# A change to a kernel

A Trainium2 kernel in raw Bass. Each change is traced through the code before it is run; then its result is given, and at the end why.

## The inputs

From the reference program:

~~~python
kernel_name = 'mk_gnn_preln_d4_gnn_r16_e114c2'
~~~

The reference program's inputs, by name, type and shape:

~~~text
x: float32 [6250, 128]
src: int32 [100000]
dst: int32 [100000]
edge_attr_128: float32 [100000, 128]
edge_attr_3: float32 [100000, 3]
edge_weight: float32 [100000]
L0_gnn_W_self: float32 [128, 128]
L0_gnn_W_neigh: float32 [128, 128]
L0_gnn_bias: float32 [128]
L1_gnn_W1: float32 [128, 128]
L1_gnn_b1: float32 [128]
L1_gnn_W2: float32 [128, 128]
L1_gnn_b2: float32 [128]
L1_gnn_W3: float32 [128, 128]
L1_gnn_b3: float32 [128]
L2_gnn_W_agg: float32 [3, 128, 128]
L2_gnn_W_root: float32 [3, 128, 128]
L2_gnn_b: float32 [3, 128]
L3_gnn_W1: float32 [128, 128]
L3_gnn_as1: float32 [128]
L3_gnn_ad1: float32 [128]
L3_gnn_We1: float32 [3, 128]
L3_gnn_ae1: float32 [128]
L3_gnn_b1: float32 [128]
L3_gnn_g1: float32 [128]
L3_gnn_be1: float32 [128]
L3_gnn_W2: float32 [128, 128]
L3_gnn_as2: float32 [128]
L3_gnn_ad2: float32 [128]
L3_gnn_We2: float32 [3, 128]
L3_gnn_ae2: float32 [128]
L3_gnn_b2: float32 [128]
L3_gnn_g2: float32 [128]
L3_gnn_be2: float32 [128]
L3_gnn_W3: float32 [128, 128]
L3_gnn_as3: float32 [128]
L3_gnn_ad3: float32 [128]
L3_gnn_We3: float32 [3, 128]
L3_gnn_ae3: float32 [128]
L3_gnn_b3: float32 [128]
L3_gnn_g3: float32 [128]
L3_gnn_be3: float32 [128]
~~~

## The kernel

This version passes the check below. Parts that the changes do not touch are left out, as marked.

~~~python
from contextlib import ExitStack
import numpy as np
import concourse.bass as bass
from concourse import mybir
ALU = mybir.AluOpType
ACT = mybir.ActivationFunctionType
F32 = mybir.dt.float32
I32 = mybir.dt.int32
BF16 = mybir.dt.bfloat16
AX = mybir.AxisListType
P = 128
N, E, D = 6250, 100000, 128
NT = -(-N // P)
NPAD = NT * P
NLAST = N - (NT - 1) * P
CH = 7
NCH = NT // CH
CW = CH * D
ET = 784
EPAD = ET * P
HT = 8
BT = 2 * HT
ITERS = ET // BT
BE = BT * P
HE = HT * P
BODY_HALVES = 2 * ITERS
TB = 112
NB = ET // TB
ACCW = 6400
SROWS = E - (P - 1) * ET
BIGPOS = float(1 << 20)
HUGE = 1.0e30
LN2 = 0.6931471805599453
R_MAX = 5.0
DELTA = R_MAX / (D - 1)
COEFF = -0.5 / (DELTA * DELTA)
EPS = 1e-5
MAGIC = 12582912.0
K = 8
NG = ET // HT
SG = 30
FG = NG - SG
GROUP_WORDS = HT * D
SCATTER_AFTER = 8
SAGE = (0, 2, 3, 4)
GAT = (5, 6, 7)
def build(nc, a, out):
    ds = bass.ds
    with ExitStack() as ctx:
        def sb(name, shape, dt=F32):
            return ctx.enter_context(nc.sbuf_tensor(name, shape, dt))
        def sem(name):
            return ctx.enter_context(nc.semaphore(name))
        def sems(name, n):
            return [sem(f"{name}{i}") for i in range(n)]
        def dram(name, shape, dt=F32):
            return nc.dram_tensor(name, shape, dt, kind="Internal").ap()
        table = [dram("table0", (NPAD, D)), dram("table1", (NPAD, D))]
        seg_rows = dram("seg_rows", (NPAD, D))
        flats = dram("flats", (4, EPAD))
        flat_bf = dram("flat_bf", (10, EPAD), BF16)
        prod_rows = dram("prod_rows", (EPAD, D))
        first_of_tile = dram("first_of_tile", (ET,), I32)
        node_table = dram("node_table", (NPAD, 4))
        at_first = dram("at_first", (EPAD, 2))
        at_last = dram("at_last", (EPAD, 2))
        staged = dram("staged", (P, SG * GROUP_WORDS))
        al_flat = dram("al_flat", (EPAD,))
        ex_flat = dram("ex_flat", (EPAD,))
        X = sb("X", [P, NT * D])
        H = sb("H", [P, ACCW])
        G = sb("G", [P, NT * D])
        T = sb("T", [P, NT * D])
        acc = sb("acc", [P, ACCW])
        rows = sb("rows", [P, BT, D])
        onehot = sb("onehot", [P, BT, D])
        meta_buf = sb("meta_buf", [P, BT * 3])
        iota_coli = sb("iota_coli", [P, 1], I32)
        src_t = sb("src_t", [P, ET], I32)
        srchi_t = sb("srchi_t", [P, ET])
        loc_t = sb("loc_t", [P, ET])
        als_bf = sb("als_bf", [P, 3 * NT], BF16)
        ex_t = sb("ex_t", [P, ET])
        als_t = sb("als_t", [P, ET])
        same_s = sb("same_s", [P, ET])
        last_s = sb("last_s", [P, ET])
        seg0_row = sb("seg0_row", [1, ET], I32)
        vecs = sb("vecs", [P, 20 * D])
        mats = sb("mats", [P, 14 * D])
        iota_row = sb("iota_row", [P, D])
        iota_col = sb("iota_col", [P, 1])
        iota_int = sb("iota_int", [P, D], I32)
        ident = sb("ident", [P, P])
        before = sb("before", [P, P])
        ones = sb("ones", [P, P])
        ones_bf = sb("ones_bf", [3, P], BF16)
        pick_keep = sb("pick_keep", [6, P], BF16)
        pick_start = sb("pick_start", [6, P], BF16)
        rowmask = sb("rowmask", [P, 1])
        node_info = sb("node_info", [P, NT * 4])
# ... lines 101 to 114 left out
        PS = ctx.enter_context(nc.psum_tensor("PS", [P, 8 * 512], F32))
        iota_ps = PS[:, 8 * 512 - D:8 * 512]
        def bank(b, w=512):
            return PS[:, b * 512:b * 512 + w]
        X3 = X[:].rearrange("p (t f) -> p t f", f=D)
        G3 = G[:].rearrange("p (t f) -> p t f", f=D)
# ... lines 121 to 123 left out
        stage_in, stage_mid = stage[:, 0:CW], stage[:, 1024:1024 + CW]
        stage_out = rows[:].rearrange("p a b -> p (a b)")[:, 0:CW]
        macc = H[0:3, :]
        meta_t = G[:, 0:3 * ET]
        def scan_tmp(buf, i):
            return buf[:, i * ET:(i + 1) * ET]
        def vec(i):
            return vecs[:, i * D:(i + 1) * D]
        def vec_nodes(i, tiles=NT):
            return vec(i).unsqueeze(1).broadcast_to([P, tiles, D])
        def mat(i):
            return mats[:, i * D:(i + 1) * D]
        VEC = ["L0_gnn_bias", "L1_gnn_b3", "L2_0", "L2_1", "L2_2"]
        for l in (1, 2, 3):
# ... lines 138 to 141 left out
        MAT = ["ws_raw", "wn_raw", "ws", "wn", "W1", "W2", "W3", "agg0", "agg1", "agg2",
# ... lines 143 to 150 left out
        V = {n: i for i, n in enumerate(VEC)}
        M = {n: i for i, n in enumerate(MAT)}
# ... lines 153 to 158 left out
        def wide(buf, i):
            return buf[:, i * BE:(i + 1) * BE]
        rbf, lnp = wide(H, 0), wide(H, 1)
        attr = wide(G, 1)
        msg0 = wide(G, 2)
# ... lines 164 to 168 left out
        def real(i):
            return not isinstance(i, int) or 0 <= i < ITERS
        def wait(eng, semaphore, count):
            if not isinstance(count, int) or count > 0:
                eng.wait_ge(semaphore, count)
        def half(buf, h):
            return buf[:, h * BE // 2:(h + 1) * BE // 2]
        def banks(h):
            return PS[:, h * 1024:(h + 1) * 1024]
        dist_row = sb("dist_row", [3, BE], BF16)
        cut_row = sb("cut_row", [6, BE], BF16)
# ... lines 180 to 191 left out
        HALF_PI, NEGC, ASUM, VV, AMEAN, ALLSAME, NOLAST, PENALL, EPSC, TOTAL = 0, 1, 2, 5, 14, 17, 18, 19, 20, 21
        AMN, EDGE, THIRTY = 22, 25, 40
        def col(i, n=1):
            return cols[:, i:i + n]
        Gs = [scan_tmp(G, i) for i in range(8)]
        Hs = [scan_tmp(H, i) for i in range(4)]
# ... lines 198 to 221 left out
        flats_ready = sem("flats_ready")
        flats_stored = sem("flats_stored")
        blocks_loaded = sem("blocks_loaded")
        seg0_ready = sem("seg0_ready")
        seg0_stored = sem("seg0_stored")
        seg0_loaded = sem("seg0_loaded")
        loc_ready = sem("loc_ready")
        tiles_turned = sem("tiles_turned")
        tiles_copied = sem("tiles_copied")
        tiles_ready = sem("tiles_ready")
        info_turned = sem("info_turned")
        info_ready = sem("info_ready")
        info_scattered = sem("info_scattered")
        info_loaded = sem("info_loaded")
        info_cols = sem("info_cols")
        h_ready = sem("h_ready")
        h_chunks = sem("h_chunks")
        table_stored = sem("table_stored")
        p_staged = sem("p_staged")
        p_turned = sem("p_turned")
        p_copied = sem("p_copied")
        p_product = sem("p_product")
        p_done = sem("p_done")
        gathered = sems("gathered", 2)
        onehot_ready = sems("onehot_ready", 2)
        multiplied = sems("multiplied", 2)
        added = sems("added", 2)
        meta_staged = sems("meta_staged", 2)
        meta_added = sems("meta_added", 2)
        c_staged = sem("c_staged")
        c_product = sem("c_product")
        c_copied = sem("c_copied")
        c_stored = sem("c_stored")
        node_rows = sems("node_rows", NCH)
        dist_in = sems("dist_in", 2)
        cut_in_row = sems("cut_in_row", 2)
        attr_in = sems("attr_in", 2)
        dist_bc = sem("dist_bc")
        squared = sem("squared")
        rbf_ready = sem("rbf_ready")
        z_ready = sems("z_ready", 2)
        clamped = sems("clamped", 2)
        exp_done = sems("exp_done", 2)
        ln_done = sems("ln_done", 2)
        soft_ready = sems("soft_ready", 2)
        msg_ready = sem("msg_ready")
        msg_turned = sem("msg_turned")
        msgf_ready = sem("msgf_ready")
        keep_bc = sem("keep_bc")
# ... lines 271 to 275 left out
        scan_copied = sem("scan_copied")
        prod_stored = sems("prod_stored", 2)
        ln_in = sem("ln_in")
        ln_out = sem("ln_out")
# ... lines 280 to 285 left out
        attr_again = sem("attr_again")
        staged_out = sems("staged_out", 2)
        back_in = sems("back_in", 2)
        lo_in = sems("lo_in", 2)
        lo_bc = sems("lo_bc", 2)
        lo_hot = sems("lo_hot", 2)
        al_rows = sems("al_rows", 2)
        al_done = sems("al_done", 2)
        turn_out = sem("turn_out")
        turn_blk = sem("turn_blk")
# ... lines 296 to 304 left out
        exp_in = sem("exp_in")
        exp_out = sem("exp_out")
        ex_stored = sem("ex_stored")
        ex_loaded = sem("ex_loaded")
        ex_turned = sem("ex_turned")
        self_in = sem("self_in")
        self_out = sem("self_out")
        carry_in_ready = sem("carry_in_ready")
        carry_rows = sem("carry_rows")
        carry_scanned = sem("carry_scanned")
        carry_cols_out = sem("carry_cols_out")
        out_ready = sem("out_ready")
        out_stored = sem("out_stored")
        by_chunks = {1: 0, 3: NCH, 4: 2 * NCH, 5: 3 * NCH, 6: 4 * NCH, 7: 5 * NCH}
        whole_inputs = {0: 1, 2: 2}
        table_parts = np.cumsum([1, NCH, 1] + 5 * [NCH]).tolist()
        turn = {k: k - (k > 1) for k in range(K)}
        def taken(c):
            if c < 2 * SG:
                return (c // 2, True) if c % 2 else (SG + c // 2, False)
            return c, False
        step_of = {taken(c)[0]: c for c in range(NG)}
        def multiplied_by(k, c):
            return multiplied[c % 2], c // 2 + 1 + turn[k] * ITERS
        def gathered_by(k, g):
            return gathered[g % 2], (g // 2 + 1) * (16 * HT) + k * (ITERS * 16 * HT)
        def staged_by(l, g):
            return staged_out[g % 2], 16 * (g // 2 + 1 + l * SG // 2)
        def hold(eng):
            eng.nop(nofuse=True)
        def stepper(eng, own):
            count = {}
            def step(ins, s=own):
                count[s] = count.get(s, 0) + 1
                ins.then_inc(s, 1)
                eng.wait_ge(s, count[s])
            return step
        ctx.enter_context(nc.allow_non_contiguous_dma(reason="a few hundred single words at the start"))
        block = ctx.enter_context(nc.Block())
        @block.sync
        def _(sp):
            sp.wait_ge(pads_set, 1)
            sent = []
            def load(dst, src):
                sp.dma_start(dst, src).then_inc(loads, 16)
                sent.append(1)
            head_e = (P - 1) * ET
            for dst, name in ((dst_i, "dst"), (src_i, "src"), (ew, "edge_weight")):
                load(dst[0:P - 1, :], a[name][0:head_e].rearrange("(p j) -> p j", j=ET))
                load(dst[P - 1:P, 0:SROWS], a[name][head_e:E].unsqueeze(0))
# ... lines 355 to 391 left out
            def distances(i, h):
                wait(sp, dist_bc, i * 2 + h - 1)
                sp.dma_start(half(dist_row, h), flat_bf[0:3, ds(i * BE + h * HE, HE)]).then_inc(dist_in[h], 16)
            def attributes(i, h):
                wait(sp, msg_ready, i * 2 + h - 1)
                e = i * BE + h * HE
                tiles = HT if not isinstance(i, int) else min(HT, (E - e) // P)
                sp.dma_start(half(attr, h)[:, 0:tiles * D].rearrange("p (t f) -> p t f", f=D),
                             a["edge_attr_128"][ds(e, tiles * P), :].rearrange("(t p) f -> p t f", p=P))\
                    .then_inc(attr_in[h], 16)
                if tiles < HT:
                    e += tiles * P
                    sp.dma_start(half(attr, h)[0:E - e, tiles * D:(tiles + 1) * D], a["edge_attr_128"][e:E, :])\
                        .then_inc(attr_in[h], 16)
            def store_products(i, h):
                if real(i):
                    sp.wait_ge(scan_copied, i * 2 + h + 1)
                    sp.dma_start(prod_rows[ds(i * BE + h * HE, HE), :].rearrange("(t p) f -> p t f", p=P),
                                 half(scan_rows, h).rearrange("p (t f) -> p t f", f=D)).then_inc(prod_stored[h], 16)
            def product_transfers(i):
                for h in range(2):
                    attributes(i, h)
                    if real(i + 1):
                        distances(i + 1, h)
                    store_products(i - 2 + h, 1 - h)
                    wait(sp, start_bc, i * 2 + h - 1)
                    sp.dma_start(half(cut_row, h), flat_bf[3:9, ds(i * BE + h * HE, HE)]).then_inc(cut_in_row[h], 16)
            def store_chunk(k, c, rows3):
                sp.dma_start(table[k % 2][c * CH * P:(c + 1) * CH * P, :].rearrange("(t p) f -> p t f", p=P),
                             rows3[:, c * CH:(c + 1) * CH, :]).then_inc(table_stored, 16)
            for k in range(K):
# ... lines 423 to 435 left out
                    def take_back(g):
                        sp.wait_ge(*staged_by(l, g))
                        if g >= 2:
                            sp.wait_ge(*multiplied_by(k, step_of[g - 2]))
                        sp.dma_start(back[:, g % 2 * GROUP_WORDS:(g % 2 + 1) * GROUP_WORDS],
                                     staged[:, g * GROUP_WORDS:(g + 1) * GROUP_WORDS]).then_inc(back_in[g % 2], 16)
# ... lines 442 to 463 left out
                else:
                    sp.wait_ge(h_ready, whole_inputs[k])
                    sp.dma_start(table[k % 2].rearrange("(t p) f -> p t f", p=P), H3).then_inc(table_stored, 16)
                if k == 1:
                    for h in range(2):
                        distances(0, h)
                    for i in range(2):
                        product_transfers(i)
                    with sp.Fori(2, ITERS - 1) as i:
                        product_transfers(i)
                    product_transfers(ITERS - 1)
                    for m in range(BODY_HALVES - 3, BODY_HALVES):
                        store_products(m // 2, m % 2)
                    continue
                with sp.Fori(0, NCH) as i:
                    sp.wait_ge(c_copied, i + 1 + turn[k] * NCH)
                    sp.dma_start(seg_rows[ds(i * (CH * P), CH * P), :].rearrange("(t p) f -> p t f", p=P),
                                 stage_out.rearrange("p (t f) -> p t f", f=D)).then_inc(c_stored, 16)
# ... lines 482 to 488 left out
                             X3[:, c * CH:last_tile, :]).then_inc(out_stored, 16)
            sp.dma_start(out[(NT - 1) * P:N, :], X3[0:NLAST, NT - 1, :]).then_inc(out_stored, 16)
            sp.wait_ge(out_stored, 16 * (NCH + 1))
        @block.gpsimd
        def _(pool):
            step = stepper(pool, consts)
            step(pool.iota(iota_int[:], pattern=[[1, D]], base=0, channel_multiplier=0))
            step(pool.iota(iota_coli[:], pattern=[[0, 1]], base=0, channel_multiplier=1))
            step(pool.iota(ids_int[:], pattern=[[P, NT]], base=0, channel_multiplier=1))
            step(pool.iota(pos_i, pattern=[[P, ET]], base=0, channel_multiplier=1))
            step(pool.memset(ones[:], 1.0))
            step(pool.memset(ident[:], 0.0))
            step(pool.affine_select(out=ident[:], in_=ident[:], compare_op=ALU.not_equal, fill=1.0, base=0,
                                    pattern=[[-1, P]], channel_multiplier=1))
            step(pool.affine_select(out=before[:], in_=ones[:], compare_op=ALU.is_gt, fill=0.0, base=0,
                                    pattern=[[1, P]], channel_multiplier=-1))
            step(pool.affine_select(out=rowmask[:], in_=ones[:, 0:1], compare_op=ALU.is_gt, fill=0.0, base=NLAST,
                                    pattern=[[0, 1]], channel_multiplier=-1))
            def at(idx):
                return bass.IndirectOffsetOnAxis(idx, 0)
            for k in range(K):
                pool.wait_ge(table_stored, 16 * table_parts[k])
                def gathers(i, h):
                    if k == 1:
                        wait(pool, msg_ready, i * 2 + h - 1)
                    else:
                        wait(pool, multiplied[h], i + turn[k] * ITERS)
                    for j in range(h * HT, (h + 1) * HT):
                        t = i * BT + j
                        pool.indirect_dma_start(rows[:, j, :], None, table[k % 2], at(src_t[:, t:t + 1]))\
                            .then_inc(gathered[h], 16)
                def scatter_firsts(l):
                    pool.wait_ge(first_in, l + 1)
                    for t in range(NT):
                        pool.indirect_dma_start(at_first, at(firstpos[:, t:t + 1]), nd[:, 2 * t:2 * t + 2], None,
                                                bounds_check=EPAD - 1, oob_is_err=False).then_inc(first_sc, 16)
                def group(l, g):
                    if g == SCATTER_AFTER:
                        scatter_firsts(l)
                    if g < 2:
                        pool.wait_ge(multiplied[g], turn[k] * ITERS)
                    elif g < SG + 2:
                        pool.wait_ge(*staged_by(l, g - 2))
                    else:
                        pool.wait_ge(*multiplied_by(k, step_of[g - 2]))
                    for j in range(HT):
                        t = g * HT + j
                        pool.indirect_dma_start(rows[:, g % 2 * HT + j, :], None, table[k % 2], at(src_t[:, t:t + 1]))\
                            .then_inc(gathered[g % 2], 16)
                if k == 0:
                    pool.wait_ge(tiles_ready, 1)
                if k in GAT:
                    l = k - 5
                    for g in range(NG):
                        group(l, g)
# ... lines 544 to 547 left out
                if k == 0:
                    pool.wait_ge(info_ready, 1)
                    for t in range(NT):
                        pool.indirect_dma_start(node_table, at(cmap[:, t:t + 1]), node_info[:, 4 * t:4 * t + 4], None,
                                                bounds_check=NPAD - 1, oob_is_err=False).then_inc(info_scattered, 16)
                    pool.wait_ge(info_cols, 1)
                if k in GAT:
                    pool.wait_ge(last_st, 16 * (l + 1))
                    pool.wait_ge(last_fill, l + 1)
                    for t in range(NT):
                        pool.indirect_dma_start(nd[:, 2 * t:2 * t + 2], None, at_last, at(lastpos[:, t:t + 1]),
                                                bounds_check=EPAD - 1, oob_is_err=False).then_inc(last_ga, 16)
                if k == 1:
                    for h in range(2):
                        pool.wait_ge(prod_stored[h], 16 * ITERS)
                    for t in range(NT):
                        pool.indirect_dma_start(acc[:, t * D:(t + 1) * D], None, prod_rows, at(lastpos[:, t:t + 1]),
                                                bounds_check=EPAD - 1, oob_is_err=False).then_inc(node_rows[t // CH], 16)
                    continue
                for t in range(NT):
                    if t == 0 or (t + 1) % CH == 0:
                        pool.wait_ge(c_stored, 16 * min(NCH, (t + 1) // CH + 1) + turn[k] * (NCH * 16))
                    pool.indirect_dma_start(G3[:, t, :], None, seg_rows, at(cmap[:, t:t + 1])).then_inc(node_rows[t // CH], 16)
        @block.scalar
        def _(s):
# ... lines 573 to 577 left out
            def sqrt(scale, src, dst):
                nonlocal n_sqrt
                n_sqrt += 1
                s.wait_ge(var_ready, n_sqrt)
                nc.scalar.activation(dst, src, ACT.Sqrt, bias=col(EPSC), scale=scale).then_inc(std_ready, 1)
            def stage_turned(k, c):
                s.wait_ge(p_turned, c + 1 + k * NCH)
                wait(s, p_product, c + k * NCH)
                hold(s)
                nc.scalar.activation(stage_mid, PS[:, 0:CW], ACT.Copy).then_inc(p_copied, 1)
            def stage_chunks(k):
                s.wait_ge(c_product, turn[k] * NCH)
                for c in range(NCH):
                    if k == 5:
                        sqrt(1.0 / D, stat1[:, c * CH:(c + 1) * CH], stat1[:, c * CH:(c + 1) * CH])
                    s.wait_ge(h_chunks, by_chunks[k] + c + 1)
                    s.wait_ge(p_turned, c + k * NCH)
                    nc.scalar.activation(stage_in, H[:, c * CW:(c + 1) * CW], ACT.Copy).then_inc(p_staged, 1)
                    stage_turned(k, c)
            def stage_rows(k):
                s.wait_ge(h_ready, whole_inputs[k])
                with s.Fori(0, NCH) as i:
                    s.wait_ge(p_turned, i + k * NCH)
                    hold(s)
                    nc.scalar.activation(stage_in, H[:, ds(i * CW, CW)], ACT.Copy).then_inc(p_staged, 1)
                    stage_turned(k, i)
            def stage_products():
                for c in range(NCH):
                    s.wait_ge(node_rows[c], 2 * CH * 16)
                    s.wait_ge(p_turned, c + NCH)
                    nc.scalar.activation(stage_in, acc[:, c * CW:(c + 1) * CW], ACT.Copy).then_inc(p_staged, 1)
                    stage_turned(1, c)
            def stage_segments(k):
                for h in range(2):
                    s.wait_ge(added[h], (turn[k] + 1) * (ITERS * HT))
                with s.Fori(0, NCH) as i:
                    s.wait_ge(c_product, i + turn[k] * NCH)
                    hold(s)
                    nc.scalar.activation(stage_in, acc[:, ds(i * CW, CW)], ACT.Copy).then_inc(c_staged, 1)
            def product_slot(i, h):
                i0, m0 = i + 1, (i + 1) * 2 + h
                i1, h1 = (i + 1, 0) if h else (i, 1)
                m1 = i1 * 2 + h1
                if real(i0):
                    s.wait_ge(dist_bc, m0 + 1)
                    wait(s, z_ready[1], m0 - 1)
                    hold(s)
                    nc.scalar.activation(half(rbf, h), banks(h), ACT.Square, bias=col(NEGC)).then_inc(squared, 1)
                scan_copy(*((i, 0) if h else (i - 1, 1)))
                if real(i0):
                    s.wait_ge(squared, m0 + 1)
                    nc.scalar.activation(half(rbf, h), half(rbf, h), ACT.Exp, scale=COEFF).then_inc(rbf_ready, 1)
                if real(i1):
                    s.wait_ge(z_ready[1], m1 + 1)
                    s.wait_ge(soft_ready[0], m1 + 1)
                    logarithm(1, h1, m1)
                if real(i0):
                    s.wait_ge(z_ready[0], m0 + 1)
                    wait(s, soft_ready[1], m0 - 1)
                    logarithm(0, h, m0)
            def logarithm(n, h, m):
                hold(s)
                nc.scalar.activation(half(lnp, h), banks(h), ACT.Relu, bias=bias_cols[:, 2 + n:3 + n], scale=-1.0)\
                    .then_inc(clamped[n], 1)
                s.wait_ge(clamped[n], m + 1)
                nc.scalar.activation(half(lnp, h), half(lnp, h), ACT.Exp, bias=col(THIRTY), scale=-1.0)\
                    .then_inc(exp_done[n], 1)
                s.wait_ge(exp_done[n], m + 1)
                nc.scalar.activation(half(lnp, h), half(lnp, h), ACT.Ln, bias=1.0).then_inc(ln_done[n], 1)
            def scan_copy(i, h):
                if real(i):
                    s.wait_ge(scan_turned, i * 2 + h + 1)
                    wait(s, prod_stored[h], i * 16)
                    hold(s)
                    nc.scalar.activation(half(scan_rows, h), banks(2 + h), ACT.Copy).then_inc(scan_copied, 1)
            for k in range(K):
                if k in (0, 2):
# ... lines 655 to 662 left out
                if k == 0:
                    s.wait_ge(tiles_ready, 1)
                    with s.Fori(0, ITERS) as i:
                        for h in range(2):
                            s.wait_ge(multiplied[h], i + turn[0] * ITERS)
                            hold(s)
                            nc.scalar.activation(meta_buf[:, h * HT * 3:(h + 1) * HT * 3],
# ... lines 670 to 708 left out
        def _(pe):
# ... lines 710 to 715 left out
            mm(PS[:, 512:513], mat(M["W2"]), ones[:, 0:1], start=True, stop=True)
            mm(PS[:, 1024:1025], before[:], col(TOTAL), start=True, stop=True)
            mm(PS[:, 1536:1539], ones[:], col(ASUM, 3), start=True, stop=True).then_inc(pre_out, 1)
            pe.wait_ge(blocks_loaded, 64)
# ... lines 720 to 728 left out
            def chunk_product(k, i):
                pe.wait_ge(p_staged, i + 1 + k * NCH)
                wait(pe, p_copied, i + k * NCH)
                for j in range(CH):
                    last = tr(PS[:, j * D:(j + 1) * D], stage_in[:, j * D:(j + 1) * D], ident[:])
                last.then_inc(p_turned, 1)
                pe.wait_ge(p_copied, i + 1 + k * NCH)
                wait(pe, p_done, i + k * NCH)
                for j in range(CH):
                    turned_rows = stage_mid[:, j * D:(j + 1) * D]
                    last = mm(PS[:, 1024 + j * D:1024 + (j + 1) * D], turned_rows, row_matrix[k], start=True, stop=True)
                    if k in GAT:
                        o = 2048 + (i * CH + j) * 2
                        last = mm(PS[:, o:o + 2], turned_rows, gat_a[:, 2 * (k - 5):2 * (k - 4)], start=True, stop=True)
                last.then_inc(p_product, 1)
            def rows_product(k):
                if k in GAT:
                    for i in range(NCH):
                        chunk_product(k, i)
                else:
                    with pe.Fori(0, NCH) as i:
                        chunk_product(k, i)
            def segment_product(k):
                with pe.Fori(0, NCH) as i:
                    pe.wait_ge(c_staged, i + 1 + turn[k] * NCH)
                    pe.wait_ge(c_copied, i + turn[k] * NCH)
                    for j in range(CH):
                        last = mm(PS[:, 1024 + j * D:1024 + (j + 1) * D], stage_in[:, j * D:(j + 1) * D],
                                  seg_matrix[k], start=True, stop=True)
                    last.then_inc(c_product, 1)
            def edge_pass(k):
                with pe.Fori(0, ITERS) as i:
                    for h in range(2):
                        pe.wait_ge(gathered[h], (i + 1) * (16 * HT) + k * (ITERS * 16 * HT))
                        pe.wait_ge(onehot_ready[h], i + 1 + turn[k] * ITERS)
                        pe.wait_ge(added[h], i * HT + turn[k] * (ITERS * HT))
                        if k == 0:
                            pe.wait_ge(meta_staged[h], i + 1)
                            pe.wait_ge(meta_added[h], i * HT)
                        for j in range(HT):
                            o, r = h * 1024 + j * D, h * HT + j
                            last = mm(PS[:, o:o + D], rows[:, r, :], onehot[:, r, :], start=True, stop=True)
                            if k == 0:
                                last = mm(PS[0:3, 2048 + o:2048 + o + D], meta_buf[:, 3 * r:3 * r + 3],
                                          onehot[:, r, :], start=True, stop=True)
                        last.then_inc(multiplied[h], 1)
            def weighted_pass(k):
                for c in range(NG):
                    g, is_staged = taken(c)
                    h = c % 2
                    if is_staged:
                        pe.wait_ge(back_in[g % 2], 16 * (g // 2 + 1 + (k - 5) * SG // 2))
                        block = back[:, g % 2 * GROUP_WORDS:(g % 2 + 1) * GROUP_WORDS]
                    else:
                        pe.wait_ge(*gathered_by(k, g))
                        block = rows[:, g % 2 * HT:(g % 2 + 1) * HT, :].rearrange("p a b -> p (a b)")
                    pe.wait_ge(onehot_ready[h], c // 2 + 1 + turn[k] * ITERS)
                    pe.wait_ge(added[h], (c // 2) * HT + turn[k] * (ITERS * HT))
                    for j in range(HT):
                        o = h * 1024 + j * D
# ... lines 789 to 791 left out
            def filter_step(n, i, h):
                if real(i):
                    pe.wait_ge(soft_ready[0] if n else rbf_ready, i * 2 + h + 1)
                    for q in (2 * h, 2 * h + 1):
                        last = mm(bank(q), mat(M["W2" if n else "W1"]), rbf[:, q * 512:(q + 1) * 512],
                                  start=True, stop=True)
                    last.then_inc(z_ready[n], 1)
            def spread_distances(i, h):
                if real(i):
                    pe.wait_ge(dist_in[h], (i + 1) * 16)
                    wait(pe, soft_ready[1], i * 2 + h - 1)
                    for q in (2 * h, 2 * h + 1):
                        last = mm(bank(q), ones_bf[:], dist_row[:, q * 512:(q + 1) * 512], start=True, stop=True)
                    last.then_inc(dist_bc, 1)
            def turn_messages(i, h):
                if real(i):
                    pe.wait_ge(msg_ready, i * 2 + h + 1)
                    wait(pe, scan_copied, i * 2 + h - 1)
                    for j in range(h * HT, (h + 1) * HT):
                        last = tr(PS[:, 2048 + j * D:2048 + (j + 1) * D], msg0[:, j * D:(j + 1) * D], ident[:])
                    last.then_inc(msg_turned, 1)
            def spread_cutoffs(i, h, pick, after, done):
                if real(i):
                    pe.wait_ge(cut_in_row[h], (i + 1) * 16)
                    pe.wait_ge(after, i * 2 + h + 1)
                    for q in (2 * h, 2 * h + 1):
                        last = mm(bank(4 + q), pick[:], cut_row[:, q * 512:(q + 1) * 512], start=True, stop=True)
                    last.then_inc(done, 1)
            def turn_scans(i, h):
                if real(i):
                    pe.wait_ge(scanned, i * 2 + h + 1)
                    for j in range(h * HT, (h + 1) * HT):
                        last = tr(PS[:, 2048 + j * D:2048 + (j + 1) * D], prod[:, j * D:(j + 1) * D], ident[:])
                    last.then_inc(scan_turned, 1)
            def product_slot(i, h):
                filter_step(1, *((i + 1, 0) if h else (i, 1)))
                spread_cutoffs(i, h, pick_keep, msgf_ready, keep_bc)
                filter_step(0, i + 1, h)
                spread_cutoffs(i, h, pick_start, keep_ready, start_bc)
                turn_messages(*((i + 1, 0) if h else (i, 1)))
                spread_distances(*((i + 2, 0) if h else (i + 1, 1)))
                turn_scans(i, h)
            n_carry = 0
            def carries(n):
                nonlocal n_carry
                for _ in range(n):
                    n_carry += 1
                    pe.wait_ge(carry_in_ready, n_carry)
                    tr(PS[0:1, 3072:3072 + P], carry_cols[:, 0:1], ident[:])
                    tr(PS[0:1, 3072 + P:3072 + 2 * P], carry_cols[:, 1:2], ident[:]).then_inc(carry_rows, 1)
                    pe.wait_ge(carry_scanned, n_carry)
                    tr(PS[:, 3584:3585], carry_row[0:1, 3 * P:4 * P], ident[0:1, 0:1]).then_inc(carry_cols_out, 1)
            def attention(l):
                def spread(i, h):
                    pe.wait_ge(lo_in[h], (i + 1 + l * ITERS) * 16)
                    pe.wait_ge(lo_hot[h], i + l * ITERS)
                    for q in (2 * h, 2 * h + 1):
                        last = mm(bank(q), ones_bf[0:1, :], lo_row[:, q * 512:(q + 1) * 512], start=True, stop=True)
                    last.then_inc(lo_bc[h], 1)
                def candidates(i, h):
                    pe.wait_ge(lo_hot[h], i + 1 + l * ITERS)
                    pe.wait_ge(al_done[h], i + l * ITERS)
                    for j in range(HT):
                        o = (4 + h) * 512 + j * NT
                        for part in range(3):
                            last = mm(PS[:, o:o + NT], hot_bf[:, h, j, :], als_bf[:, part * NT:(part + 1) * NT],
                                      start=(part == 0), stop=(part == 2))
                    last.then_inc(al_rows[h], 1)
# ... lines 860 to 879 left out
            def statistics(l):
                for n in range(2):
                    for c in range(NCH):
                        if n == 0:
                            pe.wait_ge(sum_in, 2 * l * NCH + c + 1)
                        else:
                            pe.wait_ge(squares, l * NCH + c + 1)
                        for t in range(c * CH, (c + 1) * CH):
                            last = mm(PS[:, 0:D], ones[:], (G3 if n else H3)[:, t, :],
                                      start=(t == 0), stop=(t == NT - 1))
                    last.then_inc(sum_out, 1)
            for k in range(K):
                if k > 2:
                    pe.wait_ge(c_copied, turn[k] * NCH)
                if k != 1:
                    rows_product(k)
# ... lines 896 to 924 left out
        def _(v):
# ... lines 926 to 971 left out
            def in_parts(parts, x):
                step(copy(parts[0], x))
                step(tt(x, x, parts[0], ALU.subtract))
                step(copy(parts[1], x))
                step(tt(x, x, parts[1], ALU.subtract))
                step(copy(parts[2], x))
# ... lines 978 to 1025 left out
            def layer_input(k):
                step(reduce(stat0, X3, AX.X, ALU.add))
                step(ts(stat0, stat0, -1.0 / D, None, ALU.mult))
                step(tt(H3, X3, stat0.unsqueeze(2).broadcast_to([P, NT, D]), ALU.add))
                sq = acc[:, 0:NT * D]
                step(tt(sq, H[:, 0:NT * D], H[:, 0:NT * D], ALU.mult))
                reduce(stat1, sq.rearrange("p (t f) -> p t f", f=D), AX.X, ALU.add).then_inc(var_ready, 1)
                v.wait_ge(std_ready, vars_done(1))
                step(recip(stat1, stat1))
                step(stt(H3, H3, 0.0, stat1.unsqueeze(2).broadcast_to([P, NT, D]), ALU.max, ALU.mult), h_ready)
            def normalize(x, scratch, mean, var, h):
                tiles = [P, CH, D]
                step(reduce(mean, x, AX.X, ALU.add))
                step(ts(mean, mean, -1.0 / D, None, ALU.mult))
                step(tt(h, x, mean.unsqueeze(2).broadcast_to(tiles), ALU.add))
                step(tt(scratch, h, h, ALU.mult))
                reduce(var, scratch, AX.X, ALU.add).then_inc(var_ready, 1)
                v.wait_ge(std_ready, vars_done(1))
                step(recip(var, var))
                step(stt(h, h, 0.0, var.unsqueeze(2).broadcast_to(tiles), ALU.max, ALU.mult), h_chunks)
            def chunk_product(k, c):
                v.wait_ge(p_product, c + 1 + k * NCH)
                copy(T[:, c * CW:(c + 1) * CW], PS[:, 1024:1024 + CW]).then_inc(p_done, 1)
            n_vars = 0
            def vars_done(n):
                nonlocal n_vars
                n_vars += n
                return n_vars
            def rows_product(k):
                with v.Fori(0, NCH) as i:
                    v.wait_ge(p_product, i + 1 + k * NCH)
                    hold(v)
                    copy(T[:, ds(i * CW, CW)], PS[:, 1024:1024 + CW]).then_inc(p_done, 1)
                v.wait_ge(p_done, NCH + k * NCH)
            def zero_acc(k):
                step(memset(acc[:], 1.0 if k == 1 else 0.0))
            def make_onehot(k, i, h, loc):
                ranks = iota_ps if k > 1 else iota_row[:]
                tt(onehot[:, h * HT:(h + 1) * HT, :], ranks.unsqueeze(1).broadcast_to([P, HT, D]),
                   loc[:, ds(i * BT + h * HT, HT)].unsqueeze(2).broadcast_to([P, HT, D]), ALU.is_equal)\
                    .then_inc(onehot_ready[h], 1)
            def add_windows(i, h, sums, after, first):
                for j in range(HT):
                    for windows, dst, done, before_pass in sums:
                        at = dst[:, ds(first[j], D)]
                        if j in after:
                            v.wait_ge(*after[j])
                        if j == 0:
                            v.wait_ge(done[1 - h], (i + h) * HT + before_pass)
                        else:
                            v.wait_ge(done[h], i * HT + j + before_pass)
                        tt(at, at, windows[:, j * D:(j + 1) * D], ALU.add).then_inc(done[h], 1)
            seg_regs = [v.alloc_register(f"segment{j}") for j in range(HT)]
            def tile_segments(i, h):
                v.load(seg_regs, seg0_row[0:1, ds(i * BT + h * HT, HT)])
                return [v.snap(r, min_val=0, max_val=ACCW - D) for r in seg_regs]
            def edge_pass(k):
                def add_half(i, h):
                    first = tile_segments(i, h)
                    ready = {0: (multiplied[h], i + 1 + turn[k] * ITERS)}
                    sums = [(PS[:, h * 1024:(h + 1) * 1024], acc, added, turn[k] * ITERS * HT)]
                    if k == 0:
                        sums.append((PS[0:3, 2048 + h * 1024:2048 + (h + 1) * 1024], macc, meta_added, 0))
                    add_windows(i, h, sums, ready, first)
                for h in range(2):
                    make_onehot(k, 0, h, loc_t)
                with v.Fori(0, ITERS - 1) as i:
                    for h in range(2):
                        add_half(i, h)
                        v.wait_ge(multiplied[h], i + 1 + turn[k] * ITERS)
                        make_onehot(k, i + 1, h, loc_t)
                for h in range(2):
                    add_half(ITERS - 1, h)
            def weighted_pass(k):
                def weight(c, j):
                    t = taken(c)[0] * HT + j
                    return ts(onehot[:, c % 2 * HT + j, :], iota_ps, loc_t[:, t:t + 1], ex_t[:, t:t + 1],
                              ALU.is_equal, ALU.mult)
                for c in range(2):
                    for j in range(HT):
                        last = weight(c, j)
                    last.then_inc(onehot_ready[c], 1)
                before_pass = turn[k] * ITERS * HT
                for c in range(NG):
                    h, i = c % 2, c // 2
                    t = taken(c)[0] * HT
                    v.load(seg_regs, seg0_row[0:1, t:t + HT])
                    first = [v.snap(r, min_val=0, max_val=ACCW - D) for r in seg_regs]
                    v.wait_ge(*multiplied_by(k, c))
                    for j in range(HT):
                        if j == 0:
                            v.wait_ge(added[1 - h], (i + h) * HT + before_pass)
                        else:
                            v.wait_ge(added[h], i * HT + j + before_pass)
                        at = acc[:, ds(first[j], D)]
                        tt(at, at, PS[:, h * 1024 + j * D:h * 1024 + (j + 1) * D], ALU.add).then_inc(added[h], 1)
                        if c + 2 < NG:
                            last = weight(c + 2, j)
                    if c + 2 < NG:
                        last.then_inc(onehot_ready[h], 1)
            def messages(i, h):
                if real(i):
                    v.wait_ge(attr_in[h], (i + 1) * 16 + (16 if isinstance(i, int) and i == ITERS - 1 and h else 0))
                    v.wait_ge(gathered[h], (i + 1) * (16 * HT) + 1 * (ITERS * 16 * HT))
                    wait(v, msg_turned, i * 2 + h - 1)
                    hold(v)
                    tt(half(msg0, h), half(attr, h), rows[:, h * HT:(h + 1) * HT, :].rearrange("p a b -> p (a b)"),
                       ALU.mult).then_inc(msg_ready, 1)
            def softplus(n, i, h):
                if real(i):
                    v.wait_ge(ln_done[n], i * 2 + h + 1)
                    stt(half(filt if n else rbf, h), banks(h), bias_cols[:, n:n + 1], half(lnp, h), ALU.add, ALU.max)\
                        .then_inc(soft_ready[n], 1)
            def feature_messages(i, h):
                v.wait_ge(msg_turned, i * 2 + h + 1)
                v.wait_ge(soft_ready[1], i * 2 + h + 1)
                wait(v, scanned, i * 2 + h - 1)
                hold(v)
                stt(half(msgf, h), half(filt, h), -LN2, banks(2 + h), ALU.add, ALU.mult).then_inc(msgf_ready, 1)
            def cutoffs(i, h, out, spread, done):
                v.wait_ge(spread, i * 2 + h + 1)
                tt(half(out, h), half(msgf, h), banks(2 + h), ALU.mult).then_inc(done, 1)
            def running_products(i, h):
                v.wait_ge(start_ready, i * 2 + h + 1)
                wait(v, scanned, i * 2 + h)
                wait(v, scan_turned, i * 2 + h - 1)
                hold(v)
                e = (h * HE - 1) % BE
                scan(half(prod, h), half(keep, h), half(msgf, h), prod[:, e:e + 1], ALU.mult, ALU.add)\
                    .then_inc(scanned, 1)
            def product_slot(i, h):
                before = (i + 1, 0) if h else (i, 1)
                softplus(0, *before)
                if real(i):
                    feature_messages(i, h)
                messages(*before)
                if real(i):
                    cutoffs(i, h, keep, keep_bc, keep_ready)
                    cutoffs(i, h, msgf, start_bc, start_ready)
                softplus(1, *before)
                if real(i):
                    running_products(i, h)
            def product_pass():
                step(memset(prod, 0.0))
                for i in (-1, 0):
                    for h in range(2):
                        product_slot(i, h)
                with v.Fori(1, ITERS - 2) as i:
                    for h in range(2):
                        product_slot(i, h)
                for i in (ITERS - 2, ITERS - 1):
                    for h in range(2):
                        product_slot(i, h)
            def segments_out(k):
                with v.Fori(0, NCH) as i:
                    v.wait_ge(c_product, i + 1 + turn[k] * NCH)
                    v.wait_ge(c_stored, i * 16 + turn[k] * (NCH * 16))
                    copy(stage_out, PS[:, 1024:1024 + CW]).then_inc(c_copied, 1)
            def segment_facts():
                v.wait_ge(info_turned, 1)
                facts = PS[:, 2560:2560 + 3 * NT].rearrange("p (t c) -> p t c", c=3)
                step(copy(info3[:, :, 2:4], facts[:, :, 1:3]))
                step(copy(info3[:, :, 0], ids_int[:]))
                step(stt(info3[:, :, 1], info3[:, :, 2], 1.0, info3[:, :, 3], ALU.add, ALU.subtract))
                step(ts(stat0, info3[:, :, 3], 0.0, BIGPOS, ALU.is_equal, ALU.mult))
                step(tt(stat0, stat0, facts[:, :, 0], ALU.add))
                step(copy(cmap[:], stat0), info_ready)
            def node_facts():
                v.wait_ge(info_loaded, 16)
                step(copy(firstpos[:], info3[:, :, 1]))
                step(copy(lastpos[:], info3[:, :, 2]))
                step(ts(rcount[:], info3[:, :, 3], 1.0, None, ALU.max))
                step(recip(rcount[:], rcount[:]))
                step(copy(cmap[:], info3[:, :, 0]), info_cols)
            def chunk(buf3, c):
                return buf3[:, c * CH:(c + 1) * CH, :]
            def mean_layer(k):
                for c in range(NCH):
# ... lines 1204 to 1213 left out
                    else:
                        step(ts(chunk(H3, c), g, 0.0, None, ALU.max), h_chunks)
                    if k in (0, 4):
                        w = slice(c * CH, (c + 1) * CH)
# ... lines 1218 to 1223 left out
            def product_layer():
                step(tt(T3, T3, vec_nodes(bias_vec[1]), ALU.add))
                ts(G[:], T[:], 30.0, None, ALU.min).then_inc(ln_in, 1)
                v.wait_ge(ln_out, 1)
                step(tt(T[:], T[:], G[:], ALU.max))
                step(stt(X[:], T[:], -LN2, X[:], ALU.add, ALU.add))
            n_carry = 0
            def linked_scan(dst, d0, d1, ops, whole, start, backward=False):
# ... lines 1232 to 1248 left out
                step(copy(carry_in[:], PS[:, 3584:3585]))
                return r(dst), r(d0), r(d1), carry_in[:], *ops
            def attention(k):
                l = k - 5
# ... lines 1253 to 1264 left out
                def make_lo(i, h):
                    v.wait_ge(lo_bc[h], i + 1 + l * ITERS)
                    v.wait_ge(al_rows[h], i + l * ITERS)
                    hold(v)
                    ts(hot_bf[:, h, :, :].rearrange("p a b -> p (a b)"), PS[:, h * 1024:(h + 1) * 1024], iota_col[:],
                       None, ALU.is_equal).then_inc(lo_hot[h], 1)
                def pick(i, h):
                    at = l * ITERS + i
                    mask = Hs[h][:, 0:HT * NT].rearrange("p (t c) -> p t c", c=NT)
                    cand = PS[:, (4 + h) * 512:(4 + h) * 512 + HT * NT].rearrange("p (t c) -> p t c", c=NT)
                    v.wait_ge(al_done[h], at)
                    v.wait_ge(al_rows[h], at + 1)
                    hold(v)
                    for j in range(HT):
                        e = i * BT + (h * HT + j)
                        last = stt(mask[:, j, :], iota_row[:, 0:NT], srchi_t[:, ds(e, 1)], cand[:, j, :], ALU.is_equal,
                                   ALU.mult, accum_out=als_t[:, ds(e, 1)])
                    last.then_inc(al_done[h], 1)
# ... lines 1283 to 1401 left out
CONSTS = 9
LOADS = 12 + 20 + 11 + 9 + 2
_NAMES = ["x", "src", "dst", "edge_attr_128", "edge_attr_3", "edge_weight", "L0_gnn_W_self", "L0_gnn_W_neigh",
# ... lines 1405 to 1407 left out
def kernel(**inputs):
# ... lines 1409 to 1412 left out
    for name in _NAMES:
        x = np.ascontiguousarray(inputs[name])
        arrays[f"in_{name}"] = x
        aps[name] = nc.dram_tensor(f"in_{name}", x.shape, mybir.dt.from_np(x.dtype), kind="ExternalInput").ap()
    out = nc.dram_tensor("out_x", (N, D), F32, kind="ExternalOutput").ap()
# ... lines 1418 to 1421 left out
~~~

## The check

Each version is built for the chip and then run in the instruction-level simulator with its race detector on. The run must end, and the outputs must be finite and agree with the reference within bounds. A version can fail by a data race, a semaphore race, a deadlock, NaN or inf, wrong values, a read of memory that it has not written, or a refusal by the build. The simulator fills memory that was never written with NaN and refuses most reads of bytes that still belong to an earlier tile. The race detector takes semaphore waits and drains, with what follows from them, as order. Queue order serves between TensorE's matmuls and transposes, except in the row-tile case below; on another engine it does not order a compute instruction's write after an earlier compute instruction's read, whatever the distance. It also counts as data races, when nothing orders them, two engines on one PSUM bank and 32-partition quadrant, reads included; two matmuls from different row tiles of one tiling mode into one bank and quadrant; and two Pool instructions in which different Q7 cores both read or both write the same 16 partitions, the cores being counted from each operand's start partition. A wait on an engine's compute instruction covers its earlier compute instructions. Most reads of SBUF or PSUM bytes last written under another tensor's name are refused, padding included.

## Change 1, to the kernel above

~~~diff
--- before.py
+++ after.py
@@ -73,6 +73,7 @@
         T = sb("T", [P, NT * D])
         acc = sb("acc", [P, ACCW])
         rows = sb("rows", [P, BT, D])
+        rows_more = sb("rows_more", [P, HT, D])
         onehot = sb("onehot", [P, BT, D])
         meta_buf = sb("meta_buf", [P, BT * 3])
         iota_coli = sb("iota_coli", [P, 1], I32)
@@ -326,6 +327,8 @@
         step_of = {taken(c)[0]: c for c in range(NG)}
         def multiplied_by(k, c):
             return multiplied[c % 2], c // 2 + 1 + turn[k] * ITERS
+        def product_rows(m):
+            return rows_more[:] if m % 3 == 2 else rows[:, m % 3 * HT:(m % 3 + 1) * HT, :]
         def gathered_by(k, g):
             return gathered[g % 2], (g // 2 + 1) * (16 * HT) + k * (ITERS * 16 * HT)
         def staged_by(l, g):
@@ -510,12 +513,14 @@
                 pool.wait_ge(table_stored, 16 * table_parts[k])
                 def gathers(i, h):
                     if k == 1:
-                        wait(pool, msg_ready, i * 2 + h - 1)
+                        wait(pool, msg_ready, i * 2 + h - 2)
+                        to = product_rows(i * 2 + h)
                     else:
                         wait(pool, multiplied[h], i + turn[k] * ITERS)
-                    for j in range(h * HT, (h + 1) * HT):
-                        t = i * BT + j
-                        pool.indirect_dma_start(rows[:, j, :], None, table[k % 2], at(src_t[:, t:t + 1]))\
+                        to = rows[:, h * HT:(h + 1) * HT, :]
+                    for j in range(HT):
+                        t = i * BT + h * HT + j
+                        pool.indirect_dma_start(to[:, j, :], None, table[k % 2], at(src_t[:, t:t + 1]))\
                             .then_inc(gathered[h], 16)
                 def scatter_firsts(l):
                     pool.wait_ge(first_in, l + 1)
@@ -1123,13 +1128,13 @@
                             last = weight(c + 2, j)
                     if c + 2 < NG:
                         last.then_inc(onehot_ready[h], 1)
-            def messages(i, h):
+            def messages(i, h, m):
                 if real(i):
                     v.wait_ge(attr_in[h], (i + 1) * 16 + (16 if isinstance(i, int) and i == ITERS - 1 and h else 0))
                     v.wait_ge(gathered[h], (i + 1) * (16 * HT) + 1 * (ITERS * 16 * HT))
                     wait(v, msg_turned, i * 2 + h - 1)
                     hold(v)
-                    tt(half(msg0, h), half(attr, h), rows[:, h * HT:(h + 1) * HT, :].rearrange("p a b -> p (a b)"),
+                    tt(half(msg0, h), half(attr, h), product_rows(m).rearrange("p a b -> p (a b)"),
                        ALU.mult).then_inc(msg_ready, 1)
             def softplus(n, i, h):
                 if real(i):
@@ -1153,12 +1158,12 @@
                 e = (h * HE - 1) % BE
                 scan(half(prod, h), half(keep, h), half(msgf, h), prod[:, e:e + 1], ALU.mult, ALU.add)\
                     .then_inc(scanned, 1)
-            def product_slot(i, h):
+            def product_slot(i, h, m):
                 before = (i + 1, 0) if h else (i, 1)
                 softplus(0, *before)
                 if real(i):
                     feature_messages(i, h)
-                messages(*before)
+                messages(*before, m + 1)
                 if real(i):
                     cutoffs(i, h, keep, keep_bc, keep_ready)
                     cutoffs(i, h, msgf, start_bc, start_ready)
@@ -1169,13 +1174,14 @@
                 step(memset(prod, 0.0))
                 for i in (-1, 0):
                     for h in range(2):
-                        product_slot(i, h)
-                with v.Fori(1, ITERS - 2) as i:
+                        product_slot(i, h, i * 2 + h)
+                with v.Fori(0, (ITERS - 4) // 3) as n:
+                    for i in range(1, 4):
+                        for h in range(2):
+                            product_slot(n * 3 + i, h, i * 2 + h)
+                for i in range(ITERS - 3, ITERS):
                     for h in range(2):
-                        product_slot(i, h)
-                for i in (ITERS - 2, ITERS - 1):
-                    for h in range(2):
-                        product_slot(i, h)
+                        product_slot(i, h, i * 2 + h)
             def segments_out(k):
                 with v.Fori(0, NCH) as i:
                     v.wait_ge(c_product, i + 1 + turn[k] * NCH)
~~~

### Trace

1. The diff, hunk by hunk.
 - Hunk 1 adds `rows_more`, [128, 8, 128] F32, 4096 bytes per partition.
 - Hunk 2 adds `product_rows(m)`: slots `rows` half 0, `rows` half 1 and `rows_more`, chosen by `m % 3`.
 - Hunk 3 changes `gathers`. For k == 1 the wait becomes `msg_ready >= i * 2 + h - 2` and the destination becomes the slot of m = 2i + h. Other k keep `rows` half h. Semaphore `gathered[h]` is unchanged.
 - Hunk 4 gives `messages` a third argument `m`, used to choose the slot read.
 - Hunk 5 gives `product_slot` an `m` and passes `m + 1` to `messages`.
 - Hunk 6 re-cuts the Vector loop of `product_pass`: slots -1 and 0 unrolled, 15 trips of three iterations, then 46, 47 and 48 unrolled.

2. Space and names. `rows_more` adds 4 KiB. The declarations of `stage`, `back`, `cols`, `prod` and others are left out, so the total cannot be formed. Every read of `rows_more` follows a gather of 8 tiles, each writing [128, 128] under that name. All 8 columns of the slot are written, so no unwritten bytes remain once the gather has landed.

3. Is `m` a number on the Pool side? The lines that call `gathers` are left out. Inside it, `src_t[:, t:t + 1]` is a plain slice, where indices driven by a runtime loop use `ds(...)`, which points to a Python loop. On that reading `i * 2 + h` is an integer and `m % 3` works. On the Vector side the code passes the literal `i * 2 + h` with i in 1..3, separately from `n * 3 + i`.

4. Vector loop coverage. ITERS = 784 / 16 = 49, so (49 - 4) // 3 = 15. Trips n = 0..14 with i = 1..3 cover iterations 1..45; then 46, 47 and 48 follow. With -1 and 0 before, every iteration appears once, in order. The last message, (48, 1), comes from `product_slot(48, 0)` with integer i, so its extra 16 on `attr_in[1]` is still counted. Iteration 45 with h = 1 reaches message (46, 0), where the ordinary count is right.

5. Do reader and writer agree on slots? In `product_slot(i, h, m)` the message is m + 1: for (0, 0) it is message (0, 1), index 1. For (-1, 1), m = -1, it is message (0, 0), index 0. In trip n the true index is 6n + 2i + h + 1, and 6n is 0 modulo 3, so the slot matches. At n = 7, i = 2, h = 1 the message is (24, 0), index 48, slot 0; the code passes 6, slot 0. At the end (48, 1) is index 97, slot 1, on both sides.

6. Is a slot overwritten while being read? Gather m reuses the slot read by message m - 3. The wait is `msg_ready >= m - 2`, which means messages 0..m-3 are complete. Gather 3 waits for 1, gather 4 for 2, gather 97 for 95. Each closes the write after read on the buffer.

7. Does the first use of the slots meet old readers? `rows` was last read in k = 0 by matmuls, and `stage_out` aliases half 0. Pool waited `c_stored` up to 16 * 7 in k = 0, after all segments, so those accesses are past. After k = 1 Pool waits `prod_stored[h]` for 16 * 49 on both halves, which follows every scan and hence every message. The k = 2 gathers are therefore clear of slots 0 and 1.

8. Can two gathers be in flight on one semaphore? The three slots are counted on two semaphores: gather m increments `gathered[m % 2]` by 16 for each of its 8 DMAs. Before the change gather m + 2 waited `msg_ready >= m + 1`, so message m was done. That message had itself waited for gather m, so the semaphore had a settled value before new increments were issued. Now gather m + 2 waits `msg_ready >= m`, which covers messages 0..m-1 only.

9. Run the first trips. The base on `gathered[0]` after k = 0 is 49 * 128 = 6272. Gather 0 (i = 0, h = 0) has no wait and issues 8 DMAs on `gathered[0]`. Gather 1 issues 8 on `gathered[1]`. Gather 2 (i = 1, h = 0) has count 2 - 2 = 0, and `wait` emits nothing for 0. It issues 8 more DMAs on `gathered[0]` into `rows_more`, with gather 0 possibly still running. Message 0 waits `gathered[0] >= 6272 + 128 = 6400`. That value is reachable with part of gather 0 and part of gather 2, since 256 increments are outstanding.

10. Does anything else settle gather 0 before gather 2 is issued? Pool has no wait on `gathered` in the printed `gathers`. Issue order on the Pool queue is not completion order: the Trainium skill's DMA page states that nothing orders DMAs across the 16 engines. It warns that two DMAs in flight on one semaphore let a wait pass early through the later one's increments. It asks for one semaphore per in-flight slot.

11. Middle trip. Gather 50 (i = 25, h = 0) waits `msg_ready >= 48`, so messages 0..47 are done. Message 47 proves gather 47 on `gathered[1]`, and message 46 proves gather 46 on `gathered[0]`. Nothing proves gather 48 on `gathered[0]`. Message 48 waits for 6272 + 25 * 128 = 9472, which gather 50's increments can help to meet. The overlap recurs up to gather 97 against gather 95: its wait of 95 covers messages 0..94 only.

12. Could this surface as a plain data race instead? Message 0 reads `rows` half 0 behind a wait that does not strictly cover gather 0's writes, so that read is exposed too. The root is the ambiguous wait: increments of gathers m and m + 2 are both unordered with the wait for gather m. The ambiguity is in the wait graph from gather 2 on, whatever the simulated timing, whereas stale values would depend on timing.

13. Weighing. Slot choice, loop cut and buffer reuse all close. `gathered[h]` does not: three slots are in flight on two semaphores, and `gathered[0] >= 6400` can be met by gather 2's increments. The forecast is a semaphore race at the first messages of layer 1; the exposed read of `rows` is its consequence and ranks second.

Verdict before the run: it fails with a semaphore race (chance of passing: 5 in 100).

### Result

The version failed with a semaphore race.

~~~text
SemaphoreRace: DVE (I-30224) waits for semaphore $134 gathered0 >= 6400, which can be met by Pool (I-3645) (incremented it to 6288), Pool (I-3648) (incremented it to 6304), Pool (I-3651) (incremented it to 6320), Pool (I-3654) (incremented it to 6336), Pool (I-3657) (incremented it to 6352), Pool (I-3660) (incremented it to 6368), Pool (I-3663) (incremented it to 6384), Pool (I-3666) (incremented it to 6400) and also by Pool (I-3693) (incremented it to 6416), Pool (I-3696) (incremented it to 6432), Pool (I-3699) (incremented it to 6448), Pool (I-3702) (incremented it to 6464), Pool (I-3705) (incremented it to 6480), Pool (I-3708) (incremented it to 6496), Pool (I-3711) (incremented it to 6512), Pool (I-3714) (incremented it to 6528): on hardware the wait may pass after either.
~~~

## Trying a fix

Step 9 found it: the Vector wait `gathered0 >= 6400` counts the increments 6288 to 6400, while those printed as 6416 to 6528 come from gather 2. A repair must order each gather after the landing of gather m - 2; a Pool wait supplies that without moving later layers' counts.

~~~diff
--- before.py
+++ after.py
@@ -515,4 +515,5 @@
                     if k == 1:
                         wait(pool, msg_ready, i * 2 + h - 2)
+                        pool.wait_ge(gathered[h], i * (16 * HT) + ITERS * 16 * HT)
                         to = product_rows(i * 2 + h)
                     else:
~~~

Gather 2 is now issued only once `gathered[0]` has reached 6400, so its increments follow the ones that message 0 counts, and the same holds up to gather 97. The awaited gathers are already issued, so no cycle arises, and no total changes. Three slots and the later `msg_ready` bound stay. A fault hidden behind this one, in the re-cut Vector loop or in left-out lines, remains a small risk; passing is likely. Chance of passing: 92 in 100.

The patched version passed the check.

The run confirms that the Pool wait removes the race; the patched version was not run on a chip. The patch cures the fault and keeps the three slots. It gives up gathers m - 2 and m in flight together, because Pool holds gather m until gather m - 2 has landed. "A repair must order each gather after the landing of gather m - 2" is too strong: one completion semaphore per slot would also do, with its own counts.

## Why change 1 failed

The deciding rule, that with two DMAs in flight on one semaphore a wait for the earlier one's count can be met by the later one's increments, is from the Trainium skill's DMA page, which reports stale data on trn2. A later increment is safe when it is ordered after the wait, or after the increments which that wait counted. The passing kernel had the first: with `i * 2 + h - 1`, gather m + 2 followed message m, which had waited for gather m. Stale rows are possible on a chip too; this kernel was not run there.

The trace in hindsight. The forecast was right, and steps 8 and 9 decided it. One step says too much: in step 11 message 47 does not prove gather 47, nor message 46 gather 46, because gathers 49 and 48 can already be adding to the same semaphores when those messages wait. For the same reason step 13's closed buffer reuse holds against the earlier read, as step 6 says, but not against late writes of gather m - 3. Neither slip changes the forecast. Step 3 rested on left-out lines, the calls of `gathers`; the separate Pool instruction ids fit its reading of an unrolled loop. The exposed read of `rows` in step 12 is the same fault, not a second one, and the patched version does not have it. Step 2 left the space sum open; the version was built before its run reported the race, so `rows_more` fits.

To carry over. When a change adds a buffer slot so that DMAs run further ahead, check that the completion semaphores grow with the slots, or that before a gather increments a semaphore again, that semaphore's earlier gather is already known to have landed.
